# A change to a kernel

A Trainium2 kernel in raw Bass. Each change is traced through the code before it is run; then its result is given, and at the end why.

## The inputs

From the reference program:

~~~python
kernel_name = 'mk_flamingo_gated_d2_seqx_r4_1961b1'
~~~

The reference program's inputs, by name, type and shape:

~~~text
x: float32 [2, 1024, 256]
ctx_1024: float32 [2, 64, 256]
fside_Bx8xSxS2_0: float32 [2, 8, 1024, 64]
mask_BxSxS2_ik0: int32 [2, 1024, 64]
g_xattn: float32 [2]
g_ffn: float32 [2]
L0_xattn_gamma: float32 [256]
L0_xattn_beta: float32 [256]
L0_ffn_clip_x: float32 [1]
L0_ffn_clip_down: float32 [1]
L0_ffn_w_gate: float32 [704, 256]
L0_ffn_w_up: float32 [704, 256]
L0_ffn_w_down: float32 [256, 704]
L1_xattn_wq: float32 [256, 256]
L1_xattn_bq: float32 [256]
L1_xattn_wk: float32 [256, 256]
L1_xattn_bk: float32 [256]
L1_xattn_wv: float32 [256, 256]
L1_xattn_bv: float32 [256]
L1_xattn_wo: float32 [256, 256]
L1_xattn_bo: float32 [256]
L1_ffn_gate_w: float32 [256, 8]
L1_ffn_w1: float32 [8, 256, 512]
L1_ffn_b1: float32 [8, 512]
L1_ffn_w2: float32 [8, 512, 256]
L1_ffn_b2: float32 [8, 256]
L1_ffn_ln_g: float32 [8, 256]
L1_ffn_ln_b: float32 [8, 256]
~~~

## The kernel

This version passes the check below. Parts that the changes do not touch are left out, as marked.

~~~python
from contextlib import ExitStack
import concourse.bass as bass
from concourse import mybir
ALU = mybir.AluOpType
ACT = mybir.ActivationFunctionType
AX = mybir.AxisListType
F32 = mybir.dt.float32
BF16 = mybir.dt.bfloat16
I32 = mybir.dt.int32
I16 = mybir.dt.int16
U32 = mybir.dt.uint32
P = 128
LOWEST = -3.4028234663852886e38
FARTHEST = 3.3e38
NONE = 3.4e38
MASKED = -1e30
ROUND = 12582912.0
QMAX = 127.0
RENORM = 1e-5
H0, H1 = 8, 16
TOP = 32
def flamingo_kernel(nc, x, ctx_in, fside, mask, g_xattn, g_ffn, gamma0, beta0, clip_x, clip_down, w_gate, w_up,
                    w_down, wq, bq, wk, bk, wv, bv, wo, bo, gate_w, w1, b1, w2, b2, ln_g, ln_b, out):
    B, S, D = x.shape
    S2 = ctx_in.shape[1]
    I = w_gate.shape[0]
    E, _, F = w1.shape
    NT = B * S // P
    TB = S // P
    DC = D // P
    FC = F // P
    IC = -(-I // P)
    IR = I - (IC - 1) * P
    NG = 4
    GT = NT // NG
    GN = GT * P
    DH0, DH1 = D // H0, D // H1
    KP0, KP1 = H0 // 2, H1 // 2
    HC0, HC1 = H0 // DC, H1 // DC
    VW0, VW1 = DH0 + 1, 2 * DH1
    RW = P // 2
    PAIR_AT = [c * HC1 // 2 + r * 2 + m for r in range(2) for c in range(DC) for m in range(2)]
    UNITS = [(c, n) for n in range(NG) for c in range(IC - 1)]
    for n in range(NG // 2):
        UNITS.insert((n + 1) * (IC - 1) + n, (IC - 1, n))
    UNIT_AT = {cn: k for k, cn in enumerate(UNITS)}
    NU = len(UNITS)
    GU = [UNIT_AT[(c, n)] for n in range(3) for c in range(IC - 1)] + [UNIT_AT[(IC - 1, 0)]]
    GU += [UNIT_AT[(c, 3)] for c in range(IC - 1)] + [UNIT_AT[(IC - 1, 1)]]
    GU_BANKS = ((0, 1), (2, 3), (6, 7))
    XQ_AT = {2: 1, IC - 1: 2, 2 * (IC - 1): 3}
    ROUND_VECTOR = (1, 3, 5)
    DUE = [max(UNIT_AT[(IC - 2, n)], UNIT_AT[(IC - 1, n % 2)]) + 1 for n in range(NG)]
    NX = 2 * B * S // P + E - 1
    NXT, NY = 5, 3
    KEEP_X, KEEP_H, KEEP_E = (7, 8), (12, 20), 29
    CHUNKS = ((0, 4), (4, 8), (8, 12), (12, 14), (14, 16))
    CAP = NT
    TT = 136
    TROWS = 68
    GROUPS = ((0, 3), (3, 6), (6, 9), (9, 11), (11, 12), (12, 13), (13, 15), (15, 16))
    BATCHES = ((0, 1), (1, 2), (2, 4), (4, 8), (8, 16), (16, NX))
    SUM_AT = [t1 + 4 if t1 < 9 else t1 + 3 for _, t1 in GROUPS]
    RANK_AT = [a + 1 for a in SUM_AT]
    GROUP_OF = [next(g for g, (a, b) in enumerate(GROUPS) if a <= t < b) for t in range(NT)]
    BATCH_OF = [next(g for g, (a, b) in enumerate(BATCHES) if a <= k < b) for k in range(NX)]
    EARLY = {NT - 7: -3, NT - 5: -2, NT - 3: -1}
    assert TT >= E * CAP + NX - 2 * NT and TROWS * 2 == TT
    assert (S2, DC, IR, NT, B) == (64, 2, 64, 16, 2)
    with ExitStack() as stack:
        def sb(name, shape, dt=F32):
            return stack.enter_context(nc.sbuf_tensor(name, shape, dt))
        def sem(name):
            return stack.enter_context(nc.semaphore(name))
        PS = [stack.enter_context(nc.psum_tensor(f"bank{i}", [P, 512], F32)) for i in range(8)]
        X = sb("X", [P, NT, D])
        XN = sb("XN", [P, NT, D])
        R = sb("R", [P, 14336])
        WR = sb("WR", [P, 8192])
        EPB = sb("EPB", [P, 4, 1024])
        EB = EPB[:, 0:2]
        PB = EPB[:, 2:4]
        xn_t = sb("xn_t", [P, 2, D])
        xT = sb("xT", [P, 2, DC, P])
        qT = sb("qT", [P, 2, DC, P])
        o_t = sb("o_t", [P, 2, D])
        oT = sb("oT", [P, 2, DC, P])
        tmp = sb("tmp", [P, 2, D])
        ident = sb("ident", [P, P])
        ident_b = sb("ident_b", [P, P], BF16)
# ... lines 91 to 133 left out
        mv = sb("mv", [P, 5, NT, 2])
# ... lines 135 to 161 left out
        table = nc.dram_tensor("slot_table", [TT * P, 3], F32, kind="Internal").ap()
        xn_d = nc.dram_tensor("tokens", [B * S + P, D], F32, kind="Internal").ap()
        y_d = nc.dram_tensor("result", [2 * B * S + TT * P, D], F32, kind="Internal").ap()
# ... lines 165 to 298 left out
        down_scaled = sem("down_scaled")
        x2_added = sem("x2_added")
        x2_ready = sem("x2_ready")
        rs2_ready = sem("rs2_ready")
# ... lines 303 to 353 left out
        def load_y(eng, k, i):
            t0, t1 = CHUNKS[i]
            eng.dma_start(y01[:, k, t0:t1], y_d[k * B * S:(k + 1) * B * S].rearrange(
                "(p t) d -> p t d", p=P)[:, t0:t1]).then_inc(ld_y[k][i], 16)
        @block.sync
        def _(sp):
            def load_aw(t):
                if t >= 4:
                    sp.wait_ge(over_ready, t - 3)
                b, tb = t // TB, t % TB
                sp.dma_start(aw[:, t % 4].rearrange("p (h k) -> p h k", h=H0),
                             fside[b, :, tb * P:(tb + 1) * P, :].rearrange("h p k -> p h k")).then_inc(ld_aw[t % 4], 16)
            def load_x(g):
                sp.dma_start(X[:, g * GT:(g + 1) * GT], x_tiles[:, g * GT:(g + 1) * GT]).then_inc(ld_x[g], 16)
            load_aw(0)
            load_x(0)
# ... lines 370 to 403 left out
            sp.wait_ge(v0_ready, 1)
            sp.dma_start(xn_d[B * S:B * S + P], tmp[:, 0]).then_inc(prefilled, 16)
            for t in range(8, NT):
                load_aw(t)
# ... lines 408 to 434 left out
        def _(pool):
            n_step = [0]
            def link(ins):
                n_step[0] += 1
                ins.then_inc(pool_step, 1)
                pool.wait_ge(pool_step, n_step[0])
            def rstd(which, t0, t1, eps, done):
                pool.wait_ge((stats0, o0_ready, x1_ready, x2_ready, x3_ready)[which], t1)
                r, m = rs[:, which, t0:t1], mv[:, which, t0:t1]
                link(nc.gpsimd.tensor_scalar(r, m[:, :, 1], eps, None, ALU.add))
                link(nc.gpsimd.tensor_tensor(r, r, minus_half[:, 0:t1 - t0], ALU.pow))
                if t1 - t0 == 1:
                    nc.gpsimd.tensor_scalar(nb[:, which, t0:t1], m[:, :, 0], r, -1.0, ALU.mult, ALU.mult).then_inc(done, 1)
                else:
                    link(nc.gpsimd.tensor_tensor(nb[:, which, t0:t1], m[:, :, 0], r, ALU.mult))
                    nc.gpsimd.tensor_scalar(nb[:, which, t0:t1], nb[:, which, t0:t1], -1.0, None, ALU.mult).then_inc(done, 1)
            def select_head(sel, dh, n):
                link(nc.gpsimd.affine_select(out=sel[:], in_=sel[:], compare_op=ALU.is_ge, fill=0.0, base=0,
                                             pattern=[[-dh, n]], channel_multiplier=1))
                link(nc.gpsimd.affine_select(out=sel[:], in_=sel[:], compare_op=ALU.is_ge, fill=0.0, base=dh - 1,
                                             pattern=[[dh, n]], channel_multiplier=-1))
            def keys0(b):
                for c in range(DC):
                    last = nc.gpsimd.tensor_tensor(
                        K0[:, b, c].rearrange("p (h k) -> p h k", h=HC0),
                        ctxT[:, c, b * S2:(b + 1) * S2].unsqueeze(1).to_broadcast([P, HC0, S2]),
                        sel0[:].unsqueeze(2).to_broadcast([P, HC0, S2]), ALU.mult)
                last.then_inc(k0_ready, 1)
# ... lines 463 to 483 left out
            nc.gpsimd.affine_select(out=count_m[:, 0], in_=count_m[:, 0], compare_op=ALU.not_equal, fill=-float(S2),
                                    base=0, pattern=[[-1, P]], channel_multiplier=1).then_inc(consts, 1)
            rstd(0, 0, 1, 1e-5, rs0_ready)
            pool.wait_ge(ctxT_ready, 1)
            keys0(0)
            rstd(0, 1, 2, 1e-5, rs0_ready)
            rstd(0, 2, 3, 1e-5, rs0_ready)
            rstd(0, 3, 4, 1e-5, rs0_ready)
            pool.wait_ge(ld_ctxd, 16 * 4)
            for half in range(2):
                r = slice(half * S2, (half + 1) * S2)
                link(nc.gpsimd.memset(V0[r, :, :, half, DH0:VW0], 1.0))
                link(nc.gpsimd.tensor_copy(V0[r, :, :, half, 0:DH0],
                                           ctx_d[r].rearrange("p b (j a w) -> p b j a w", a=2, w=DH0)[:, :, :, half]))
            nc.gpsimd.memset(tmp[:, 0], 0.0).then_inc(v0_ready, 1)
            def exceed(t):
                u = t % 2
                pool.wait_ge(cut_ready, t + 1)
                if t >= 2:
                    pool.wait_ge(over_tr, t - 1)
                nc.gpsimd.tensor_tensor(over[:, u].rearrange("p (h k) -> p h k", h=H0),
                                        aw[:, t % 4].rearrange("p (h k) -> p h k", h=H0),
                                        cut[:, u].unsqueeze(2).to_broadcast([P, H0, S2]), ALU.subtract).then_inc(over_ready, 1)
            exceed(0)
            for it in range(NT + 2):
                t = it - 1
                if 0 <= t < NT:
                    pool.wait_ge(xn0_ready, t + 1)
                    if t == 0:
                        pool.wait_ge(scaled, 1)
                    nc.gpsimd.tensor_tensor(X[:, t], X[:, t], bet[:], ALU.add).then_inc(xb0_ready, 1)
                t = it - 2
                if 0 <= t < NT - 2:
                    pool.wait_ge(on_ready, t + 1)
                    link(nc.gpsimd.tensor_tensor(o_t[:, t % 2], o_t[:, t % 2], gam[:], ALU.mult))
                    pool.wait_ge(xb0_ready, t + 1)
                    nc.gpsimd.tensor_tensor(X[:, t], X[:, t], o_t[:, t % 2], ALU.add).then_inc(x1_added, 1)
                if it == 1:
                    nc.gpsimd.memset(upper_b[:], 0.0)
# ... lines 523 to 555 left out
                if 5 <= it <= 10:
                    j, half = (it - 5) // 2, (it - 5) % 2
                    src, dst = ((gn, gq), (un, uq), (dn, dq))[j]
                    pool.wait_ge(wround, j + 1)
                    s16 = src.bitcast(I16).rearrange("p c (d two) -> p c d two", two=2)[:, :, :, 0]
                    s16, dst = ((s16[:, half:half + 1], dst[:, half:half + 1]) if j == 2 else
                                (s16[:, :, half * P:(half + 1) * P], dst[:, :, half * P:(half + 1) * P]))
                    nc.gpsimd.tensor_scalar(dst, s16, QMAX, -QMAX - 1.0, ALU.min, ALU.max).then_inc(wquant, 1)
                if 11 <= it <= 14:
                    if it == 11:
                        pool.wait_ge(prefilled, 16 * 3)
                        pool.wait_ge(k1T_ready, 1)
                    b, c = (it - 11) // DC, (it - 11) % DC
                    nc.gpsimd.tensor_tensor(
                        K1[:, b, c].rearrange("p (h k) -> p h k", h=HC1),
                        k1T[:, c, b * S2:(b + 1) * S2].unsqueeze(1).to_broadcast([P, HC1, S2]),
                        sel1[:].unsqueeze(2).to_broadcast([P, HC1, S2]), ALU.mult).then_inc(k1_built, 1)
                if it == 12:
                    pool.wait_ge(wscale, 3)
                    for c in range(DC):
                        last = nc.gpsimd.tensor_scalar(sd_diag[:, c], ident[:], sd[:, c:c + 1], None, ALU.mult)
                    last.then_inc(sd_diag_ready, 1)
                t = it + 4
                if t < NT:
                    rstd(0, t, t + 1, 1e-5, rs0_ready)
                t = it - 2
                if 0 <= t < NT - 3:
                    rstd(2, t, t + 1, 1e-5, rs1_ready)
                if it + 1 < NT - 1:
                    exceed(it + 1)
                t = it - 1
                if 0 <= t < NT:
                    rstd(1, t, t + 1, 1e-5, rso_ready)
                if it == NT - 1:
                    rstd(2, NT - 3, NT - 2, 1e-5, rs1_ready)
            for t in range(NT - 2, NT):
                rstd(2, t, t + 1, 1e-5, rs1_ready)
            for q, k in enumerate(GU):
                if q % 2 == 1:
                    pool.wait_ge(up_ready, q // 2 + 1)
                    nc.gpsimd.tensor_tensor(hid[:, k], silu_odd[q // 2 % 2], up_s[:, q // 2 % 2], ALU.mult).then_inc(hid_pool_ready, 1)
            for t in range(NT):
                pool.wait_ge(down_scaled, t + 1)
                nc.gpsimd.tensor_tensor(X[:, t], tmp[:, t % 2], X[:, t], ALU.add).then_inc(x2_added, 1)
                if t % GT == 1 and t > 1:
                    rstd(3, t - 1 - GT, t - 1, 1e-5, rs2_ready)
            rstd(3, NT - GT, NT, 1e-5, rs2_ready)
            def put(t):
                if t == 0:
                    pool.wait_ge(prefilled, 16 * 3)
                pool.wait_ge(slots_ready, GROUP_OF[t] + 1)
                for k in range(2):
                    nc.gpsimd.indirect_dma_start(
                        out=table[:, :], out_offset=bass.IndirectOffsetOnAxis(ap=slot[:, k, t:t + 1], axis=0),
                        in_=pair[:, k, t], in_offset=None).then_inc(paired, 16)
            for it in range(-4, NT + 7):
                t = it + 4
                if t < NT:
                    pool.wait_ge(xn2_ready, t + 1)
                    nc.gpsimd.tensor_tensor(X[:, t], X[:, t], bo_bc[:], ALU.add).then_inc(x2b_ready, 1)
                for t in range(NT):
                    t0, t1 = GROUPS[GROUP_OF[t]]
                    if it == RANK_AT[GROUP_OF[t]] and t == t0:
                        put(t)
                t = it - 1
                if 0 <= t < NT:
                    rstd(4, t, t + 1, 1e-5, rs3_ready)
                for t in range(NT):
                    t0, t1 = GROUPS[GROUP_OF[t]]
                    if it == RANK_AT[GROUP_OF[t]] + (t - t0) // 3 and t > t0:
                        put(t)
            def token(k):
                return bass.IndirectOffsetOnAxis(ap=tab[:, k].bitcast(U32)[:, 1:2], axis=0)
            def result(k):
                return bass.IndirectOffsetOnAxis(ap=tab[:, k].bitcast(U32)[:, 2:3], axis=0)
            pool.wait_ge(xn_stored, 16 * NT)
            pool.wait_ge(prefilled, 16 * 3)
            for it in range(-NXT, NX + 2):
                k = it - 2
                if 0 <= k:
                    pool.wait_ge(yw_ready, k + 1)
                    nc.gpsimd.indirect_dma_start(out=y_d[:, :], out_offset=result(k), in_=y_t[:, k % NY],
                                                 in_offset=None).then_inc(y_stored[k % NY], 16)
                if 0 <= it < NX:
                    pool.wait_ge(r_ready, it + 1)
                    r = rsx[:, it % 2:it % 2 + 1]
                    link(nc.gpsimd.tensor_scalar(r, mvx[:, it % 2, 1:2], 1e-6, None, ALU.add))
                    nc.gpsimd.tensor_tensor(r, r, minus_half[:, 0:1], ALU.pow).then_inc(rsx_ready, 1)
                k = it + NXT
# ... lines 645 to 653 left out
        def _(pe):
            def matmul(out, lhsT, rhs, start=True, stop=True):
                return nc.tensor.matmul(out, lhsT, rhs, start=start, stop=stop)
            def keep_clock(bank, n):
                for _ in range(n):
                    matmul(PS[bank][:].rearrange("p (c n) -> p c n", n=P), ident_b[:],
                           ones_b[:].unsqueeze(1).to_broadcast([P, 4, P]))
# ... lines 661 to 665 left out
            def x_transpose(t):
                pe.wait_ge(xn0_ready, t + 1)
                if t >= 1:
                    pe.wait_ge(xT_ready, t)
                if t >= 3:
                    pe.wait_ge(signsT_ready, t - 2)
                for c in range(DC):
                    last = nc.tensor.transpose(PS[6][:, c * P:(c + 1) * P], xn_t[:, t % 2, c * P:(c + 1) * P], ident[:])
                last.then_inc(x_tr, 1)
            def over_transpose(t):
                pe.wait_ge(over_ready, t + 1)
                pe.wait_ge(xT_ready, min(t + 3, NT))
                if t >= NT - 2:
                    pe.wait_ge(signsT_ready, t)
                for j in range(KP0):
                    last = nc.tensor.transpose(PS[6][:, j * P:(j + 1) * P], over[:, t % 2, j * P:(j + 1) * P], ident[:])
                last.then_inc(over_tr, 1)
            def count(t):
                if t == 0:
                    pe.wait_ge(consts, 2)
                else:
                    pe.wait_ge(p0_ready, t)
                pe.wait_ge(signsT_ready, t + 1)
                for g in range(2):
                    last = matmul(PS[4][:], count_m[:, g], signsT[:, t % 2, g], start=(g == 0), stop=(g == 1))
                last.then_inc(counted, 1)
            def exp_transpose(t):
                pe.wait_ge(exp0, t + 1)
                if t >= 1:
                    pe.wait_ge(e0T_ready, t)
                for j in range(KP0):
                    last = nc.tensor.transpose(PS[2][:, j * P:(j + 1) * P], e0[:, t % 2, j * P:(j + 1) * P], ident[:])
                last.then_inc(e0_tr, 1)
            def values0(t):
                b = t // TB
                pe.wait_ge(p0_ready, t + 1)
                if t == 0:
                    pe.wait_ge(v0_ready, 1)
                else:
                    pe.wait_ge(o0_ready, t)
                for j in range(KP0):
                    last = matmul(PS[3][:, j * 2 * VW0:(j + 1) * 2 * VW0], p0T[:, t % 2, j * P:(j + 1) * P],
                                  V0[:, b, j].rearrange("p a w -> p (a w)"))
                last.then_inc(pv0, 1)
            def scores_of(t):
                u, b = t % 2, t // TB
                pe.wait_ge(xT_ready, t + 1)
                if t % TB == 0:
                    pe.wait_ge(k0_ready, b + 1)
                if t >= 2:
                    pe.wait_ge(exp0, t - 1)
                for c in range(DC):
                    last = matmul(PS[u][:, c * HC0 * S2:(c + 1) * HC0 * S2], xT[:, u, c], K0[:, b, c])
                last.then_inc(scores0, 1)
# ... lines 720 to 724 left out
            for it in range(NT + 1):
# ... lines 726 to 737 left out
                if 1 <= it <= 4:
                    w = it - 1
                    if w == 0:
                        pe.wait_ge(ld_wattn, 16 * 4)
                    else:
                        pe.wait_ge(wT_ready, w)
                    for dc in range(DC):
# ... lines 745 to 817 left out
            def spread(column, n):
                pe.wait_ge(max_ready, n)
                nc.tensor.transpose(PS[4][:, 0:P], column.to_broadcast([P, P]), ident[:]).then_inc(max_spread, 1)
# ... lines 821 to 828 left out
            for q, k in enumerate(GU):
# ... lines 830 to 834 left out
                if q >= 3:
                    pe.wait_ge(silu_ready, q - 2)
                    pe.wait_ge(hid_ready, (q - 3) // 2 + 1) if q % 2 == 1 else pe.wait_ge(up_ready, (q - 3) // 2 + 1)
                m = P if c < IC - 1 else IR
                for j, w in ((0, gT), (1, uT)):
# ... lines 840 to 848 left out
            def down_product(t):
                n, i = t // GT, t % GT
                half = n // 2
                parts = [(UNIT_AT[(c, n)], c, 0, P) for c in range(IC - 1)]
                parts.append((UNIT_AT[(IC - 1, n % 2)], IC - 1, half * IR, IR))
                pe.wait_ge(hq_ready, DUE[n])
                if t >= 2:
                    pe.wait_ge(down_scaled, t - 1)
                for q, (k, c, p0_, m) in enumerate(parts):
                    last = matmul(PS[6 + t % 2][:, 0:D], hq[p0_:p0_ + m, k, i * P:(i + 1) * P], dT[p0_:p0_ + m, c],
                                  start=(q == 0), stop=(q == IC - 1))
                last.then_inc(down_ps, 1)
            def x2_transpose(t):
                pe.wait_ge(xn2_ready, t + 1)
                if t >= 1:
                    pe.wait_ge(x2T_ready, t)
                if t >= 6:
                    pe.wait_ge(x3T_ready, t - 5)
                for c in range(DC):
                    last = nc.tensor.transpose(PS[4][:, c * P:(c + 1) * P], xn_t[:, t % 2, c * P:(c + 1) * P], ident[:])
                last.then_inc(x2_tr, 1)
            def x3_transpose(t):
                pe.wait_ge(xn3_ready, t + 1)
                pe.wait_ge(x2T_ready, min(t + 5, NT))
                if t >= 1:
                    pe.wait_ge(x3T_ready, t)
                for c in range(DC):
                    last = nc.tensor.transpose(PS[4][:, D + c * P:D + (c + 1) * P], XN[:, t, c * P:(c + 1) * P], ident[:])
                last.then_inc(x3_tr, 1)
            def queries1(t):
                pe.wait_ge(x2T_ready, t + 1)
                if t >= 1:
                    pe.wait_ge(q1_ready, t)
                if t >= 6:
                    pe.wait_ge(gate_ready, t - 5)
                for ec in range(DC):
                    for dc in range(DC):
                        last = matmul(PS[5][:, ec * P:(ec + 1) * P], wT[:, 0, dc, ec * P:(ec + 1) * P], xT[:, t % 2, dc],
                                      start=(dc == 0), stop=(dc == DC - 1))
                last.then_inc(q1_ps, 1)
            def gate_scores(t):
                pe.wait_ge(x3T_ready, t + 1)
                pe.wait_ge(q1_ready, min(t + 5, NT))
                if t >= 1:
                    pe.wait_ge(gate_ready, t)
                for c in range(DC):
                    last = matmul(PS[5][:, D:D + E], x3T[:, t % 2, c], gw[:, c], start=(c == 0), stop=(c == DC - 1))
                last.then_inc(gate_ps, 1)
# ... lines 897 to 910 left out
            def probs_transpose(t):
                pe.wait_ge(exp1, t + 1)
                if t >= 1:
                    pe.wait_ge(p1T_ready, t)
                for j in range(KP1):
                    last = nc.tensor.transpose(PS[2 + j // 4][:, (j % 4) * P:(j % 4 + 1) * P],
                                               EB[:, t % 2, j * P:(j + 1) * P], ident[:])
                last.then_inc(p1_tr, 1)
            def values(t):
# ... lines 920 to 922 left out
                else:
                    pe.wait_ge(down_scaled, NT)
                for c in range(DC):
                    for j in range(c * KP1 // DC, (c + 1) * KP1 // DC):
# ... lines 927 to 932 left out
            def project(t):
                pe.wait_ge(o1_ready, t + 1)
                if t >= 1:
                    pe.wait_ge(x3_ready, t)
                for c in range(DC):
                    last = matmul(PS[7][:, 0:D], oT[:, t % 2, c], wT[:, 3, c], start=(c == 0), stop=(c == DC - 1))
                last.then_inc(proj_ps, 1)
            pe.wait_ge(k1_built, 4)
            pe.wait_ge(v1_ready, 4)
            def prefix(g):
                t0, t1 = GROUPS[g]
                pe.wait_ge(x3_ready, min(SUM_AT[g], NT))
                pe.wait_ge(mb_ready, 2 * g + 1)
                dst = PS[7][:, D:D + (t1 - t0) * E]
                matmul(dst, upper_b[:], mb[:, t0:t1].rearrange("p t e -> p (t e)"), stop=False)
                matmul(dst, ones_b[:], msum[:, t0:t1].rearrange("p t e -> p (t e)"), start=False).then_inc(prefix_ps, 1)
            def stages(it):
                for stage, t in ((attention_scores, it + 1), (probs_transpose, it),
                                 (queries1, it + 2), (gate_scores, it - 3), (project, it - 1), (x2_transpose, it + 3),
                                 (x3_transpose, it - 2), (values, it)):
                    if 0 <= t < NT:
                        stage(t)
                for g, (t0, t1) in enumerate(GROUPS):
                    if it == SUM_AT[g]:
                        prefix(g)
# ... lines 958 to 969 left out
            def token_transpose(k):
                pe.wait_ge(ld_xt[k % NXT], 16 * (k // NXT + 1))
                if k >= 2:
                    pe.wait_ge(xeT_ready, k - 1)
                for c in range(DC):
                    last = nc.tensor.transpose(PS[7 * (k % 2)][:, c * P:(c + 1) * P], xt[:, k % NXT, c * P:(c + 1) * P],
                                               ident[:])
                last.then_inc(xe_tr, 1)
            def up(k):
                pe.wait_ge(w1c_ready, k + 1)
                pe.wait_ge(xeT_ready, k + 1)
                if k >= 2:
                    pe.wait_ge(gelu_ready, k - 1)
                for c in range(FC):
                    for dc in range(DC):
                        last = matmul(PS[1 + k % 2][:, c * P:(c + 1) * P], w1c[:, k % 2, dc, c * P:(c + 1) * P],
                                      xT[:, k % 2, dc], start=(dc == 0), stop=(dc == DC - 1))
                last.then_inc(h_ps, 1)
            def down_expert(k):
                e = pe.value_load(tile_e[0:1, k:k + 1], min_val=0, max_val=E - 1)
                pe.wait_ge(gelu_ready, k + 1)
                if k >= 2:
                    pe.wait_ge(r_ready, k - 1)
                for c in range(FC):
                    last = matmul(PS[5 + k % 2][:, 0:D], hT[:, k % 2, c * P:(c + 1) * P], w2s[:, bass.ds(e, 1), c],
                                  start=(c == 0), stop=(c == FC - 1))
                last.then_inc(o_ps, 1)
# ... lines 997 to 1001 left out
        def _(act):
            n_step = [0]
            def link(ins):
                n_step[0] += 1
                ins.then_inc(act_step, 1)
                act.wait_ge(act_step, n_step[0])
            def normalise(dst, src, which, t):
                return nc.scalar.activation(dst, src, ACT.Identity, scale=rs[:, which, t:t + 1], bias=nb[:, which, t:t + 1])
            def fetch(function, i):
                nc.scalar.activation(warm[:, i:i + 1], minus_half[:, 0:1], function)
            def norm0(t):
                if t >= 2:
                    act.wait_ge(x_tr, t - 1)
                normalise(xn_t[:, t % 2], X[:, t], 0, t).then_inc(xn0_ready, 1)
            def negate(t):
                act.wait_ge(halved, t + 1)
                top = halves[:, t % 2, 1]
                nc.scalar.activation(top, top, ACT.Copy, scale=-1.0).then_inc(negated, 1)
# ... lines 1020 to 1024 left out
            def evac_x(t):
                act.wait_ge(x_tr, t + 1)
                if t >= 2:
                    act.wait_ge(scores0, t - 1)
                nc.scalar.activation(xT[:, t % 2].rearrange("p c n -> p (c n)"), PS[6][:, 0:D],
                                     ACT.Copy).then_inc(xT_ready, 1)
            def exponentials0(t):
                u = t % 2
                act.wait_ge(nmax0, t + 1)
                if t >= 2:
                    act.wait_ge(e0_tr, t - 1)
                if t >= 4:
                    act.wait_ge(o0_ready, t - 3)
                for h in range(H0):
                    last = nc.scalar.activation(e0[:, u, h * S2:(h + 1) * S2], PS[u][:, h * S2:(h + 1) * S2], ACT.Exp,
                                                bias=nmax[:, u, h:h + 1], accum_out=ssum[:, t % 4, h:h + 1])
                last.then_inc(exp0, 1)
            def evac_exp(t):
                act.wait_ge(e0_tr, t + 1)
                if t >= 2:
                    act.wait_ge(p0_ready, t - 1)
                nc.scalar.activation(e0T[:, t % 2], PS[2][:], ACT.Copy).then_inc(e0T_ready, 1)
# ... lines 1047 to 1134 left out
            def round_x(g):
                nc.scalar.activation(XN[:, g * GT:(g + 1) * GT], XN[:, g * GT:(g + 1) * GT], ACT.Identity, scale=isx,
                                     bias=rnd).then_inc(xr_ready, 1)
            def evac_xq(g):
                act.wait_ge(xq_tr, g + 1)
                nc.scalar.activation(xqT[:, :, g * GN:(g + 1) * GN],
                                     PS[4 + g % 2][:].bitcast(BF16).rearrange("p (c n) -> p c n", c=DC),
                                     ACT.Copy).then_inc(xqT_ready, 1)
# ... lines 1143 to 1165 left out
            def exponentials(t):
                u = t % 2
                act.wait_ge(nmax1, t + 1)
                for h in range(HC1):
                    last = nc.scalar.activation(EB[:, u, h * S2:(h + 1) * S2], PS[0][:, h * S2:(h + 1) * S2], ACT.Exp,
                                                bias=nmax[:, u, h:h + 1])
                last.then_inc(half_exp1, 1)
                act.wait_ge(diff1, t + 1)
                nc.scalar.activation(EB[:, u, 512:1024], EB[:, u, 512:1024], ACT.Exp).then_inc(exp1, 1)
            for it in range(-4, NT + 5):
# ... lines 1176 to 1188 left out
                if 0 <= t < NT:
                    act.wait_ge(rs2_ready, t // GT + 1)
                    if t >= 2:
                        act.wait_ge(x2_tr, t - 1)
# ... lines 1193 to 1266 left out
        def _(dve):
            n_step = [0]
            V = nc.vector
            def link(ins):
                n_step[0] += 1
                ins.then_inc(dve_step, 1)
                dve.wait_ge(dve_step, n_step[0])
            def stats(src, dst, done):
                link(V.bn_stats(st6[:, 0], src))
                V.bn_aggr(dst, st6[:, 0]).then_inc(done, 1)
            def mark(ins):
                n_step[0] += 1
                ins.then_inc(dve_step, 1)
                return n_step[0]
            def wait_step(n):
                dve.wait_ge(dve_step, n)
            at = {}
            def norm0_stats(t):
                dve.wait_ge(ld_x[t // GT], 16)
                at["norm0", t] = mark(V.bn_stats(st6[:, t % 4], X[:, t]))
            def norm0_moments(t):
                wait_step(at["norm0", t])
                V.bn_aggr(mv[:, 0, t], st6[:, t % 4]).then_inc(stats0, 1)
            def halve(t):
                dve.wait_ge(ld_aw[t % 4], 16 * (t // 4 + 1))
                w = aw[:, t % 4].rearrange("p (h a k) -> p h a k", h=H0, a=2)
                V.tensor_tensor(halves[:, t % 2, 1], w[:, :, 0], w[:, :, 1], ALU.max)
                V.tensor_tensor(halves[:, t % 2, 0], w[:, :, 0], w[:, :, 1], ALU.min).then_inc(halved, 1)
            def best(t, a, r):
                if r == 1:
                    wait_step(at["dropped", a])
                elif a == 0:
                    dve.wait_ge(halved, t + 1)
                else:
                    dve.wait_ge(negated, t + 1)
                for h in range(H0):
                    last = V.max(tops[:, a, h, 8 * r:8 * r + 8], halves[:, t % 2, a, h])
                at["best", a] = mark(last)
            def drop(t, a):
                wait_step(at["best", a])
                for h in range(H0):
                    last = V.match_replace(halves[:, t % 2, a, h], tops[:, a, h, 0:8], halves[:, t % 2, a, h], LOWEST)
                at["dropped", a] = mark(last)
            def cut_pairs(t):
                wait_step(at["best", 0])
                wait_step(at["best", 1])
                at["either"] = mark(V.scalar_tensor_tensor(either, tops[:, 1], -1.0, tops[:, 0], ALU.mult, ALU.max))
            def cut_least(t):
                wait_step(at["either"])
                if t >= 2:
                    dve.wait_ge(over_ready, t - 1)
                V.tensor_reduce(cut[:, t % 2], either, AX.X, ALU.min).then_inc(cut_ready, 1)
            def exceed_last(t):
                u = t % 2
                dve.wait_ge(cut_ready, t + 1)
                dve.wait_ge(over_ready, t)
                dve.wait_ge(over_tr, t - 1)
                V.tensor_tensor(over[:, u].rearrange("p (h k) -> p h k", h=H0),
                                aw[:, t % 4].rearrange("p (h k) -> p h k", h=H0),
                                cut[:, u].unsqueeze(2).to_broadcast([P, H0, S2]), ALU.subtract).then_inc(over_ready, 1)
            def keep(t):
                u = t % 2
                dve.wait_ge(counted, t + 1)
                dve.wait_ge(e0T_ready, t + 1)
                if t >= 2:
                    dve.wait_ge(pv0, t - 1)
                V.scalar_tensor_tensor(p0T[:, u], PS[4][:], limit[:, 0:1], e0T[:, u], ALU.is_lt, ALU.mult).then_inc(p0_ready, 1)
            def score_max(t):
                dve.wait_ge(scores0, t + 1)
                V.tensor_reduce(nmax[:, t % 2, 0:H0], PS[t % 2][:].rearrange("p (h k) -> p h k", h=H0), AX.X, ALU.max,
                                negate=True).then_inc(nmax0, 1)
            def values_of(t):
                return PS[3][:, 0:H0 * VW0].rearrange("p (h w) -> p h w", h=H0)
            def kept_sum(t):
                dve.wait_ge(pv0, t + 1)
                u = t % 2
                at["den"] = mark(V.scalar_tensor_tensor(den[:, u, 0:H0], ssum[:, t % 4], RENORM, values_of(t)[:, :, DH0],
                                                        ALU.mult, ALU.add))
            def kept_inverse(t):
                u = t % 2
                wait_step(at["den"])
                at["rden"] = mark(V.reciprocal(rden[:, u, 0:H0], den[:, u, 0:H0]))
            def output(t):
                u = t % 2
                wait_step(at["rden"])
                if t >= 2:
                    dve.wait_ge(x1_added, t - 1)
                at["o"] = mark(V.tensor_tensor(o_t[:, u].rearrange("p (h w) -> p h w", h=H0), values_of(t)[:, :, 0:DH0],
                                               rden[:, u, 0:H0].unsqueeze(2).to_broadcast([P, H0, DH0]), ALU.mult))
            def output_stats(t):
                wait_step(at["o"])
                at["o_st"] = mark(V.bn_stats(st6[:, 4], o_t[:, t % 2]))
            def output_moments(t):
                wait_step(at["o_st"])
                V.bn_aggr(mv[:, 1, t], st6[:, 4]).then_inc(o0_ready, 1)
            def x1_stats(t):
                dve.wait_ge(x1_added, t + 1)
                at["x1"] = mark(V.bn_stats(st6[:, 5], X[:, t]))
            def x1_moments(t):
                wait_step(at["x1"])
                V.bn_aggr(mv[:, 2, t], st6[:, 5]).then_inc(x1_ready, 1)
            def x1_absmax(t0, t1):
                dve.wait_ge(xn1_ready, t1)
                return V.tensor_reduce(amax[:, t0:t1], XN[:, t0:t1], AX.X, ALU.max, apply_absolute_value=True)
            WEIGHTS = ((gn, sgu[:, 0], isgu[:, 0]), (un, sgu[:, 1], isgu[:, 1]), (dn[:, :, 0:I], sd[:], isd[:]))
            def weight_max(j):
                dve.wait_ge(ld_wffn, 16 * 9)
                at["wmax"] = mark(V.tensor_reduce(WEIGHTS[j][1], WEIGHTS[j][0], AX.X, ALU.max, apply_absolute_value=True))
            def weight_scale(j):
                wait_step(at["wmax"])
                at["ws"] = mark(V.tensor_scalar(WEIGHTS[j][1], WEIGHTS[j][1], 1.0 / QMAX, None, ALU.mult))
            def weight_inverse(j):
                wait_step(at["ws"])
                V.reciprocal(WEIGHTS[j][2], WEIGHTS[j][1]).then_inc(wscale, 1)
            def add_late_output(t):
                dve.wait_ge(on_ready, t + 1)
                link(V.tensor_tensor(o_t[:, t % 2], o_t[:, t % 2], gam[:], ALU.mult))
                dve.wait_ge(xb0_ready, t + 1)
                V.tensor_tensor(X[:, t], X[:, t], o_t[:, t % 2], ALU.add).then_inc(x1_added, 1)
            def mask_bias():
                dve.wait_ge(ld_mask, 16)
                V.tensor_scalar(mask_b[:], mask_i[:], 0.0, MASKED, ALU.is_equal, ALU.mult).then_inc(mask_ready, 1)
            def mask_factor(step):
                dve.wait_ge(mask_ready, 1) if step == 0 else wait_step(at["mask"])
                at["mask"] = mark(
                    V.tensor_reduce(vfac[:, 0], mask_b[:], AX.X, ALU.max) if step == 0 else
                    V.tensor_scalar(vfac[:, 0], vfac[:, 0], -1.0, None, ALU.is_ge) if step == 1 else
                    V.reciprocal(vfac[:, 1], vfac[:, 0]) if step == 2 else
                    V.scalar_tensor_tensor(vfac[:, 2], vfac[:, 0], tgx[1], vfac[:, 1], ALU.mult, ALU.mult))
            def clip_sigmoid(step):
                if step == 0:
                    dve.wait_ge(clips_ready, 1)
                    at["sig"] = mark(V.tensor_scalar(esum, eclip, 1.0, None, ALU.add))
                else:
                    wait_step(at["sig"])
                    at["sig"] = mark(V.reciprocal(sig, esum))
            halve(0)
            best(0, 0, 0)
# ... lines 1405 to 1416 left out
            for it in range(NT - 1):
# ... lines 1418 to 1458 left out
                if it == 6:
                    dve.wait_ge(kv1_ps, 2)
                    for half in range(2):
                        r = slice(half * S2, (half + 1) * S2)
                        for b in range(B):
                            V.tensor_tensor(V1[r, b, :, half * DH1:(half + 1) * DH1],
                                            PS[7][r, b * D:(b + 1) * D].rearrange("p (j a w) -> p j a w", a=2, w=DH1)[:, :, half],
                                            bv_bc[r].rearrange("p (j a w) -> p j a w", a=2, w=DH1)[:, :, half],
                                            ALU.add).then_inc(v1_ready, 1)
            exceed_last(NT - 1)
            keep(NT - 2)
# ... lines 1470 to 1504 left out
            def clip_x(g):
                if g == 0:
                    dve.wait_ge(sx_ready, 1)
                    link(V.tensor_scalar(XN[:, 0:GT], XN[:, 0:GT], isx, ROUND, ALU.mult, ALU.add))
                else:
                    dve.wait_ge(xr_ready, g)
                s16 = XN[:, g * GT:(g + 1) * GT].bitcast(I16).rearrange("p t (d two) -> p t d two", two=2)[:, :, :, 0]
                V.tensor_scalar(xq[:, g * GT:(g + 1) * GT], s16, QMAX, -QMAX - 1.0, ALU.min, ALU.max).then_inc(xq_ready, 1)
            clip_x(0)
            clip_x(1)
            def hidden_max(q):
                dve.wait_ge(hid_ready, q // 2 + 1) if q % 2 == 0 else dve.wait_ge(hid_pool_ready, q // 2 + 1)
                return V.tensor_reduce(hmax[:, q:q + 1], hid[:, GU[q]], AX.X, ALU.max, apply_absolute_value=True)
            for q in range(0, NU, 2):
                k = GU[q]
                c = UNITS[k][0]
                dve.wait_ge(silu_ready, q + 1)
                V.scalar_tensor_tensor(hid[:, k], PS[GU_BANKS[q % 3][1]][:], sxgu[:, 1, c:c + 1], silu,
                                       ALU.mult, ALU.mult).then_inc(hid_ready, 1)
                if q in (0, 2):
                    clip_x(2 + q // 2)
                if q >= 2:
                    hidden_max(q - 2)
                if q >= 4:
                    hidden_max(q - 3)
            for q in (NU - 3, NU - 2, NU - 1):
                last = hidden_max(q)
            link(last)
            V.tensor_reduce(hm, hmax[:], AX.X, ALU.max).then_inc(max_ready, 1)
            dve.wait_ge(max_spread, 2)
            link(V.tensor_reduce(hmall, PS[4][:, 0:P], AX.X, ALU.max))
            link(V.tensor_scalar(sh, hmall, sig[:, 1:2], 1.0 / QMAX, ALU.mult, ALU.mult))
            link(V.reciprocal(ish, sh))
            V.tensor_scalar(shg, sh, tgf[0], None, ALU.mult).then_inc(sh_ready, 1)
            dve.wait_ge(sh_ready, 1)
            link(V.tensor_scalar(sd_bc[:], sd_bc[:], shg, None, ALU.mult))
            def clip_hidden(k):
                if k in ROUND_VECTOR:
                    wait_step(at["rounded", k])
                else:
                    dve.wait_ge(hr_ready, k + 1 - sum(r < k for r in ROUND_VECTOR))
                s16 = hid[:, k].bitcast(I16).rearrange("p (d two) -> p d two", two=2)[:, :, 0]
                V.tensor_scalar(hq[:, k], s16, QMAX, -QMAX - 1.0, ALU.min, ALU.max).then_inc(hq_ready, 1)
            def down_scale(t):
                dve.wait_ge(down_ps, t + 1)
                if t >= 2:
                    dve.wait_ge(x2_added, t - 1)
                V.tensor_tensor(tmp[:, t % 2], PS[6 + t % 2][:, 0:D], sd_bc[:], ALU.mult).then_inc(down_scaled, 1)
            def x2_stats(t):
                dve.wait_ge(x2_added, t + 1)
                at["x2", t] = mark(V.bn_stats(st6[:, t % 6], X[:, t]))
            def x2_moments(t):
                wait_step(at["x2", t])
                V.bn_aggr(mv[:, 3, t], st6[:, t % 6]).then_inc(x2_ready, 1)
            def masked_scores(t):
                u = t % 2
                dve.wait_ge(scores1, t + 1)
                if t >= 2:
                    dve.wait_ge(p1_tr, t - 1)
                S3 = [PS[r][:].rearrange("p (h k) -> p h k", h=HC1) for r in range(2)]
                V.tensor_reduce(nmax[:, u, 0:HC1], S3[0], AX.X, ALU.max, negate=True).then_inc(nmax1, 1)
                link(V.tensor_reduce(nmax[:, u, HC1:2 * HC1], S3[1], AX.X, ALU.max, negate=True))
                V.tensor_tensor(EB[:, u, 512:1024].rearrange("p (h k) -> p h k", h=HC1), S3[1],
                                nmax[:, u, HC1:2 * HC1].unsqueeze(2).to_broadcast([P, HC1, S2]),
                                ALU.add).then_inc(diff1, 1)
            dve.wait_ge(prefilled, 16 * 3)
            for k in ROUND_VECTOR:
                at["rounded", k] = mark(V.tensor_scalar(hid[:, k], hid[:, k], ish, ROUND, ALU.mult, ALU.add))
            clipped = 0
            for t in range(NT + 3):
                if t < NT:
                    n, i = t // GT, t % GT
                    more = DUE[n + 1] - DUE[n] if n + 1 < NG else 0
                    due = DUE[n] + min(more, -(-more * (i + 1) // (GT - 1)))
                    while clipped < due:
                        clip_hidden(clipped)
                        clipped += 1
                    down_scale(t)
                if t == NT:
                    masked_scores(0)
                if 0 <= t - 2 < NT:
                    x2_stats(t - 2)
                if 0 <= t - 3 < NT:
                    x2_moments(t - 3)
            s0, best8, first8, both8, s1, s2 = (gs[:, i] for i in range(6))
            diff, e21, den2 = (rt[:, i] for i in range(3))
            V.memset(gs[:, 2:4], NONE)
            link(V.memset(msum[:, 0], 0.0))
            def choose(g):
                t0, t1 = GROUPS[g]
                t = slice(t0, t1)
                dve.wait_ge(gate_ready, t1)
                link(V.tensor_scalar(s0[:, t], s0[:, t], -FARTHEST, FARTHEST, ALU.max, ALU.min))
                for i in range(t0, t1):
                    last = V.max(best8[:, i], s0[:, i])
                link(last)
            def mark_best(g):
                t0, t1 = GROUPS[g]
                t = slice(t0, t1)
                V.tensor_copy(first8[:, t, 0:1], best8[:, t, 0:1])
                V.tensor_tensor(diff[:, t], best8[:, t, 1], best8[:, t, 0], ALU.subtract).then_inc(dexp_in, 1)
                link(V.tensor_copy(both8[:, t, 0:2], best8[:, t, 0:2]))
                for i in range(t0, t1):
                    V.match_replace(s1[:, i], first8[:, i], s0[:, i], LOWEST)
                    last = V.match_replace(s2[:, i], both8[:, i], s0[:, i], LOWEST)
                link(last)
            def sum_choices(g):
                t0, t1 = GROUPS[g]
                t = slice(t0, t1)
                V.tensor_scalar(hot[:, 0, t], s1[:, t], LOWEST, None, ALU.is_equal)
                last = V.tensor_scalar(mb[:, t], s2[:, t], LOWEST, None, ALU.is_equal)
                if t1 - t0 == 1:
                    last.then_inc(mb_ready, 1)
                    dve.wait_ge(mb_ready, 2 * g + 1)
                else:
                    link(last)
                V.tensor_tensor(hot[:, 1, t], mb[:, t], hot[:, 0, t], ALU.subtract)
                for i in range(t0, t1):
                    last = V.tensor_tensor(msum[:, i + 1], msum[:, i], mb[:, i], ALU.add)
                    link(last) if i < t1 - 2 else last.then_inc(mb_ready, 1)
                    if i >= t1 - 2:
                        dve.wait_ge(mb_ready, 2 * g + 1 + i - (t1 - 2))
            def ranks(g):
                t0, t1 = GROUPS[g]
                dve.wait_ge(prefix_ps, g + 1)
                if g == 0:
                    dve.wait_ge(consts, 3)
                link(V.tensor_tensor(val[:, t0:t1], PS[7][:, D:D + (t1 - t0) * E].rearrange("p (t e) -> p t e", e=E),
                                     base8[:].unsqueeze(1).to_broadcast([P, t1 - t0, E]), ALU.add))
            def slots(g):
                t0, t1 = GROUPS[g]
                t = slice(t0, t1)
                dve.wait_ge(dexp_out, g + 1)
                if g == 0:
                    dve.wait_ge(pads_ready, 8)
                for k in range(2):
                    V.tensor_tensor(hot_val[:, k, t], hot[:, k, t], val[:, t], ALU.mult)
                link(V.tensor_scalar(den2[:, t], e21[:, t], 1.0, None, ALU.add))
                V.tensor_reduce(slot_f[:, :, t], hot_val[:, :, t], AX.X, ALU.add)
                link(V.reciprocal(den2[:, t], den2[:, t]))
            def weights(g):
                t0, t1 = GROUPS[g]
                t = slice(t0, t1)
                V.tensor_copy(slot[:, :, t], slot_f[:, :, t])
                link(V.tensor_scalar(pair[:, 0, t, 0], den2[:, t], tgf[1], None, ALU.mult))
                V.tensor_tensor(pair[:, 1, t, 0], pair[:, 0, t, 0], e21[:, t], ALU.mult).then_inc(slots_ready, 1)
            for it in range(-1, NT + 6):
# ... lines 1652 to 1676 left out
                if 0 <= t < NT:
                    dve.wait_ge(proj_ps, t + 1)
                    dve.wait_ge(x2b_ready, t + 1)
                    link(V.scalar_tensor_tensor(X[:, t], PS[7][:, 0:D], vfac[:, 2, t:t + 1], X[:, t], ALU.mult, ALU.add))
                    stats(X[:, t], mv[:, 4, t], x3_ready)
                for g, (t0, t1) in enumerate(GROUPS):
                    if it == t1 + 3 < SUM_AT[g]:
                        mark_best(g)
            dve.wait_ge(prefix_ps, len(GROUPS) + 1)
            link(V.tensor_scalar(ex[:, 0], PS[0][:, 0:E], float(P - 1), None, ALU.add))
            link(V.tensor_copy(exi[:], ex[:, 0]))
            link(V.tensor_scalar(exi[:], exi[:], 7, None, ALU.logical_shift_right))
            link(V.tensor_copy(ex[:, 1], exi[:]))
            V.tensor_scalar(ex[:, 7], ex[:, 1], -1.0, float(CAP), ALU.mult, ALU.add)
            link(V.tensor_copy(ex[:, 2], ex[:, 1]))
            i, n = 2, 1
            while n < E:
                V.tensor_copy(ex[:, i + 1, 0:n], ex[:, i, 0:n])
                link(V.tensor_tensor(ex[:, i + 1, n:E], ex[:, i, n:E], ex[:, i, 0:E - n], ALU.add))
                i, n = i + 1, 2 * n
            cmp = tile_cmp[:, :, 0:E - 1]
            link(V.tensor_tensor(cmp, tile_no[:].unsqueeze(2).to_broadcast([P, NX, E - 1]),
                                 ex[:, i, 0:E - 1].unsqueeze(1).to_broadcast([P, NX, E - 1]), ALU.is_ge))
            link(V.tensor_reduce(tile_ef[:], cmp, AX.X, ALU.add))
            link(V.tensor_tensor(cmp, cmp, ex[:, 7, 0:E - 1].unsqueeze(1).to_broadcast([P, NX, E - 1]), ALU.mult))
            V.tensor_copy(tile_e[:], tile_ef[:])
            link(V.tensor_reduce(tile_rf[:], cmp, AX.X, ALU.add))
            link(V.tensor_tensor(tile_rf[:], tile_rf[:], tile_no[:], ALU.add))
            V.tensor_copy(tile_r[:], tile_rf[:]).then_inc(tiles_ready, 1)
            dve.wait_ge(tiles_ready, 1)
            dve.wait_ge(ld_w2, 16 * 5)
            def flat(ap):
                return ap.rearrange("p a d -> p (a d)")
            def add_bias(k):
                expert[k] = dve.value_load(tile_e[0:1, k:k + 1], min_val=0, max_val=E - 1)
                dve.wait_ge(ld_xt[k % NXT], 16 * (k // NXT + 1))
                V.tensor_tensor(o_t[:, k % 2], xt[:, k % NXT], flat(b2s[:, bass.ds(expert[k], 1)]), ALU.add).then_inc(xb_ready, 1)
            expert = {}
            for it in range(-1, NX + 1):
                j, v = it - 1, (it - 1) % 2
                if 0 <= j:
# ... lines 1718 to 1720 left out
                    e = expert.pop(j)
                    link(V.scalar_tensor_tensor(y_t[:, j % NY], tmp[:, v], mvx[:, v, 0:1],
                                                flat(lgs[:, bass.ds(e, 1)]), ALU.subtract, ALU.mult))
                    V.scalar_tensor_tensor(y_t[:, j % NY], y_t[:, j % NY], rsx[:, v:v + 1], flat(lbs[:, bass.ds(e, 1)]),
                                           ALU.mult, ALU.add).then_inc(y_ready, 1)
                k, u = it, it % 2
                if 0 <= k < NX:
                    dve.wait_ge(o_ps, k + 1)
                    dve.wait_ge(xb_ready, k + 1)
                    at["r"] = mark(V.tensor_tensor(tmp[:, u], PS[5 + u][:, 0:D], o_t[:, u], ALU.add))
                if 0 <= it + 1 < NX:
                    add_bias(it + 1)
                if 0 <= k < NX:
                    wait_step(at["r"])
                    link(V.bn_stats(st6[:, u], tmp[:, u]))
                    V.bn_aggr(mvx[:, u], st6[:, u]).then_inc(r_ready, 1)
            for i, (t0, t1) in enumerate(CHUNKS):
                dve.wait_ge(ld_y[0][i], 16)
                link(V.tensor_tensor(X[:, t0:t1], X[:, t0:t1], y01[:, 0, t0:t1], ALU.add))
                dve.wait_ge(ld_y[1][i], 16)
                V.tensor_tensor(X[:, t0:t1], X[:, t0:t1], y01[:, 1, t0:t1], ALU.add).then_inc(summed, 1)
_INS = ['x', 'ctx_1024', 'fside_Bx8xSxS2_0', 'mask_BxSxS2_ik0', 'g_xattn', 'g_ffn', 'L0_xattn_gamma', 'L0_xattn_beta',
        'L0_ffn_clip_x', 'L0_ffn_clip_down', 'L0_ffn_w_gate', 'L0_ffn_w_up', 'L0_ffn_w_down', 'L1_xattn_wq',
        'L1_xattn_bq', 'L1_xattn_wk', 'L1_xattn_bk', 'L1_xattn_wv', 'L1_xattn_bv', 'L1_xattn_wo', 'L1_xattn_bo',
        'L1_ffn_gate_w', 'L1_ffn_w1', 'L1_ffn_b1', 'L1_ffn_w2', 'L1_ffn_b2', 'L1_ffn_ln_g', 'L1_ffn_ln_b']
_OUTS = [((2, 1024, 256), 'float32')]
def kernel(**inputs):
# ... lines 1748 to 1753 left out
    for name in _INS:
        a = _np.ascontiguousarray(inputs[name])
        arrays[f"in_{name}_dram"] = a
        args.append(nc.dram_tensor(f"in_{name}_dram", a.shape, _mybir.dt.from_np(a.dtype), kind="ExternalInput").ap())
    for i, (shape, dtype) in enumerate(_OUTS):
        dt = _mybir.dt.from_np(_np.dtype(dtype))
        args.append(nc.dram_tensor(f"out_{i}_dram", shape, dt, kind="ExternalOutput").ap())
# ... lines 1761 to 1765 left out
~~~

## The check

Each version is built for the chip and then run in the instruction-level simulator with its race detector on. The run must end, and the outputs must be finite and agree with the reference within bounds. A version can fail by a data race, a semaphore race, a deadlock, NaN or inf, wrong values, a read of memory that it has not written, or a refusal by the build. The simulator fills memory that was never written with NaN and refuses most reads of bytes that still belong to an earlier tile.

## Change 1, to the kernel above

~~~diff
--- before.py
+++ after.py
@@ -48,6 +48,7 @@
     GU = [UNIT_AT[(c, n)] for n in range(3) for c in range(IC - 1)] + [UNIT_AT[(IC - 1, 0)]]
     GU += [UNIT_AT[(c, 3)] for c in range(IC - 1)] + [UNIT_AT[(IC - 1, 1)]]
     GU_BANKS = ((0, 1), (2, 3), (6, 7))
+    POOL_ADDS = 2 * GT
     XQ_AT = {2: 1, IC - 1: 2, 2 * (IC - 1): 3}
     ROUND_VECTOR = (1, 3, 5)
     DUE = [max(UNIT_AT[(IC - 2, n)], UNIT_AT[(IC - 1, n % 2)]) + 1 for n in range(NG)]
@@ -594,12 +595,13 @@
                 if q % 2 == 1:
                     pool.wait_ge(up_ready, q // 2 + 1)
                     nc.gpsimd.tensor_tensor(hid[:, k], silu_odd[q // 2 % 2], up_s[:, q // 2 % 2], ALU.mult).then_inc(hid_pool_ready, 1)
-            for t in range(NT):
+            for t in range(POOL_ADDS):
                 pool.wait_ge(down_scaled, t + 1)
                 nc.gpsimd.tensor_tensor(X[:, t], tmp[:, t % 2], X[:, t], ALU.add).then_inc(x2_added, 1)
                 if t % GT == 1 and t > 1:
                     rstd(3, t - 1 - GT, t - 1, 1e-5, rs2_ready)
-            rstd(3, NT - GT, NT, 1e-5, rs2_ready)
+            for t in range(POOL_ADDS - GT, NT, GT):
+                rstd(3, t, t + GT, 1e-5, rs2_ready)
             def put(t):
                 if t == 0:
                     pool.wait_ge(prefilled, 16 * 3)
@@ -1548,10 +1550,16 @@
             def down_scale(t):
                 dve.wait_ge(down_ps, t + 1)
                 if t >= 2:
-                    dve.wait_ge(x2_added, t - 1)
+                    dve.wait_ge(x2_added, min(t - 1, POOL_ADDS))
                 V.tensor_tensor(tmp[:, t % 2], PS[6 + t % 2][:, 0:D], sd_bc[:], ALU.mult).then_inc(down_scaled, 1)
+            def add_down(t):
+                dve.wait_ge(down_scaled, t + 1)
+                at["added", t] = mark(V.tensor_tensor(X[:, t], tmp[:, t % 2], X[:, t], ALU.add))
             def x2_stats(t):
-                dve.wait_ge(x2_added, t + 1)
+                if t < POOL_ADDS:
+                    dve.wait_ge(x2_added, t + 1)
+                else:
+                    wait_step(at["added", t])
                 at["x2", t] = mark(V.bn_stats(st6[:, t % 6], X[:, t]))
             def x2_moments(t):
                 wait_step(at["x2", t])
@@ -1582,8 +1590,12 @@
                     down_scale(t)
                 if t == NT:
                     masked_scores(0)
-                if 0 <= t - 2 < NT:
+                if 0 <= t - 2 < POOL_ADDS:
                     x2_stats(t - 2)
+                if POOL_ADDS <= t - 1 < NT:
+                    x2_stats(t - 1)
+                if POOL_ADDS <= t < NT:
+                    add_down(t)
                 if 0 <= t - 3 < NT:
                     x2_moments(t - 3)
             s0, best8, first8, both8, s1, s2 = (gs[:, i] for i in range(6))
~~~

### Trace

1. Hunks in order.
 - Hunk 1 adds `POOL_ADDS = 2 * GT`. With NT = 16 and NG = 4, GT is 4 and POOL_ADDS is 8.
 - Hunk 2 (Pool): the residual-add loop runs t = 0..7 instead of 0..15. The trailing single `rstd(3, ...)` becomes a loop over `range(4, 16, 4)`. It touches X, tmp, rs, nb, mv and semaphores down_scaled, x2_added, x2_ready, rs2_ready.
 - Hunk 3 (Vector): the wait in `down_scale` is capped at 8. A new `add_down(t)` reads tmp and X, writes X and marks dve_step. `x2_stats` waits on x2_added for t < 8, else on the mark of the add.
 - Hunk 4 (Vector loop): `x2_stats(t - 2)` serves tiles 0..7, `x2_stats(t - 1)` serves tiles 8..15, and `add_down(t)` runs for 8..15.

2. Pool statistics groups. The condition `if t % GT == 1 and t > 1` previously held at t = 5, 9, 13, giving groups 0-4, 4-8, 8-12, and the tail gave 12-16. Now only t = 5 meets it, giving 0-4. The tail loop gives t = 4, 8, 12, hence 4-8, 8-12, 12-16. All four groups appear once and in order, and rs2_ready still gets four increments. `act.wait_ge(rs2_ready, t // GT + 1)` therefore keeps its meaning. No group is lost or doubled.

3. Every tile added exactly once? Pool adds 0..7. `if POOL_ADDS <= t < NT: add_down(t)` adds 8..15. The instruction has the same operands in the same order: tmp plus X into X. All three are fp32 in SBUF, start at partition 0 and have shape [128, 256]. That is legal on Vector, and the two inputs share a start quadrant, so the hang that the Trainium skill describes in "VectorE: DVE Perf Modes" has no trigger here. Writing X over its own input names each element at the same address, so no shifted overlap exists.

4. Is tmp written before `add_down` reads it? At t = 8, `down_scale(8)` writes tmp[:, 0] and increments down_scaled, the ninth increment. `add_down` begins with `dve.wait_ge(down_scaled, t + 1)`, value 9. Only `down_scale` increments that semaphore, in order, so 9 means tile 8 has completed. The same-engine read-after-write has the semaphore it needs.

5. Is tmp overwritten too early? Two slots alternate.
 - `down_scale(8)` writes slot 0, last read by Pool add 6; it waits min(7, 8) = 7, which is that add.
 - `down_scale(9)` writes slot 1, read by Pool add 7; it waits 8, exactly that add.
 - `down_scale(10)` writes slot 0, read by `add_down(8)`. Its x2_added wait stays at 8 and says nothing about that add. However, trip 9 issued `x2_stats(8)`, which runs `wait_step(at["added", 8])` before trip 10.
 - `down_scale(15)` writes slot 1, read by `add_down(13)`; trip 14 ran `x2_stats(13)` with its wait.
 So the capped wait loses no order: the statistics wait supplies it.

6. Dictionary and trip order. Trip 9 runs `down_scale(9)`, `x2_stats(7)`, `x2_stats(8)`, `add_down(9)`, `x2_moments(6)`. The key ("added", 8) was set in trip 8. Trip 8 calls `x2_stats(6)` only, since t - 1 = 7 is below 8. Trip 16 runs `masked_scores(0)`, then `x2_stats(15)` with ("added", 15) from trip 15, then `x2_moments(13)`. Trips 17 and 18 do moments 14 and 15. Each moments key exists: stats(8) in trip 9, moments(8) in trip 11; stats(7) in trip 9, moments(7) in trip 10. Total x2_ready is 16.

7. st6 slots, six in rotation by t % 6. Does the earlier `x2_stats(8)` collide with a slot in use? It writes slot 2, whose previous reader is `x2_moments(2)`, issued in trip 5. Later-issued marked steps, such as stats(4) in trip 6, were waited on before trip 9, and Vector is strict FIFO. In trip 9 the unread slots are 0, 1 and 2 for tiles 6, 7 and 8, all distinct. At trip 15, stats(14) writes slot 2, and moments(8) was issued in trip 11, followed by waits on later steps. No slot is shared.

8. dve_step numbering. `add_down` calls `mark`, which raises n_step and attaches the increment to the same instruction. Only Vector increments dve_step, in program order. At trip 16 the `link` in `masked_scores` waits for the running count, including the mark of `add_down(15)`, which depends on nothing later. No foreign increment can satisfy these waits.

9. X ordering into `add_down`. Who wrote X[:, 8..15] last? Tiles up to 13 come from Pool's x1 add and tiles 14 and 15 from `add_late_output`; both increment x1_added. Vector's `x1_stats` has `dve.wait_ge(x1_added, t + 1)`, so Vector has seen them. Earlier Scalar reads of X for norm 1 end in xn1_ready, which `x1_absmax` waits for on Vector; its calls are in lines left out, but `sx_ready` and the FFN products depend on those normalised tiles anyway.

10. X ordering out of `add_down`. Scalar reads X[:, t] for norm 2 after rs2_ready. Pool's `rstd` raised it after `x2_ready` reached t1, which came from moments that waited for stats that waited for the marked add. For tile 8 the chain is add, stats, moments, x2_ready 12, rs2_ready 3. Pool's own `X[:, t] + bo_bc` waits xn2_ready, after the same chain. Later tmp use in the expert loop is on Vector, after `x2_stats(15)` waited for the last add. No access is left loose.

11. Deadlock question: could Pool's `rstd` at t = 5 stall Vector? It waits x2_ready 4, raised by `x2_moments(3)` in trip 6. Trip 6 needs x2_added 5, and trip 7 needs x2_added 6. Adds 4 and 5 both precede that `rstd` on Pool. Trip 8 needs 7, which is add 6, after the `rstd` that trip 6 has freed. Trip 9 needs 8; add 7 needs only down_scaled 8 from trip 7. From trip 10 Vector needs no more from this Pool loop. Pool's next `rstd(3, 4, 8)` waits x2_ready 8 from trip 10.

12. Does `masked_scores(0)` in trip 16 need something later? It waits scores1, built from tile 0 through rs2_ready 1, available since the `rstd` at t = 5. The body of attention_scores is left out, but x2_ready still reaches 13 before that point, as before. Group 12-16 still waits behind it in both versions. `values` has `pe.wait_ge(down_scaled, NT)`, met by trip 15.

13. x2_added now ends at 8. Printed waits ask for at most 8: `min(t - 1, POOL_ADDS)` and `x2_stats` for t < 8, value t + 1 = 8. No printed line asks for more; unseen lines cannot be settled.

14. Weighing: no fault was found. The riskiest new access is `down_scale(10)` rewriting tmp[:, 0] after `add_down(8)`, closed by `wait_step(at["added", t])` in `x2_stats(8)`. The forecast is that the version passes.

Verdict before the run: it passes the check (chance of passing: 94 in 100).

### Result

The version passed the check. It also gave the right result on a Trainium2 chip.

## Why change 1 passed

A near version read memory that it had not written, or went out of bounds:

~~~text
RuntimeError: Attempt to read data for sbuf tensor mv (id: 60) accessed memory that's partially uninitialized
~~~

From that version to this one:

~~~diff
--- before.py
+++ after.py
@@ -1597,8 +1597,6 @@
                 if POOL_ADDS <= t < NT:
                     add_down(t)
-                if 0 <= t - 3 < POOL_ADDS:
+                if 0 <= t - 3 < NT:
                     x2_moments(t - 3)
-                if POOL_ADDS <= t - 1 < NT:
-                    x2_moments(t - 1)
             s0, best8, first8, both8, s1, s2 = (gs[:, i] for i in range(6))
             diff, e21, den2 = (rt[:, i] for i in range(3))
~~~

The place that could most easily break is the meaning of `x2_ready`. Pool's `rstd(3, t, t + GT, ...)` waits for a count, `t1`, and then reads `mv[:, 3, t0:t1]`. The count stands for "tiles 0 to t1 - 1 are written" only if the first `t1` increments come from the moments of those tiles, as they do when the moments are issued in tile order. The change moves the statistics of tiles 8 to 15 one trip earlier (`x2_stats(t - 1)`), but `if 0 <= t - 3 < NT: x2_moments(t - 3)` stays a single in-order sequence. The eighth increment therefore comes from tile 7, in trip 10.

The near version issued `x2_moments(t - 1)` for tiles 8 and up. In trip 9 it ran `x2_moments(6)`, the seventh increment, then `x2_moments(8)`, the eighth. Tile 7 came only in trip 10. Pool's wait for 8 could pass while `mv[:, 3, 7]` was still unwritten.

The message names `mv` and "partially uninitialized" memory but not the reading instruction; the likely one is the first `tensor_scalar` of `rstd(3, 4, 8)`. The deciding rule, that a counting wait does not identify which tile raised it, comes from the code; the unwritten read comes from the message. The change passed the simulator and gave the right result on a chip; the near version on a chip is not run.

The trace in hindsight. The forecast was right. Step 6 decided it, with step 11's "`rstd(3, 4, 8)` waits x2_ready 8 from trip 10": recounted, `x2_moments(7)` is issued at t = 10 and is the eighth increment. Step 14 ranked `down_scale(10)` over `add_down(8)` as riskiest; that reuse is closed as stated, but the near version broke elsewhere, at the order of increments on `x2_ready`, which the trace used without naming it as a condition. Step 9 rests partly on left-out calls of `x1_stats` and `x1_absmax`, step 12 on attention_scores, and step 13 on unseen waits. The pass settles those doubts for the simulator run, and the chip result was right too.

To carry over. When some tiles' work is moved earlier in a software pipeline, check that every semaphore read as "tiles 0 to n - 1 are done" is still incremented in tile order across the trip where the two schedules meet.
